# A change to a kernel

A Trainium2 kernel in raw Bass. Each change is traced through the code before it is run; then its result is given, and at the end why.

## The inputs

From the reference program:

~~~python
kernel_name = 'mk_conv_attn_hybrid_d2_conv_nchw256_r2_608108'
~~~

The reference program's inputs, by name, type and shape:

~~~text
x: float32 [8, 128, 32, 32]
L0_conv_wq: float32 [16, 128]
L0_conv_bq: float32 [16]
L0_conv_wk: float32 [16, 128]
L0_conv_bk: float32 [16]
L0_conv_wv: float32 [128, 128]
L0_conv_bv: float32 [128]
L1_attn_g_in_w: float32 [384, 128]
L1_attn_g_in_b: float32 [384]
L1_attn_g_out_w: float32 [128, 128]
L1_attn_g_out_b: float32 [128]
L1_attn_t_in_w: float32 [384, 128]
L1_attn_t_in_b: float32 [384]
L1_attn_t_out_w: float32 [128, 128]
L1_attn_t_out_b: float32 [128]
L1_attn_fus_w1: float32 [256, 256]
L1_attn_fus_b1: float32 [256]
L1_attn_fus_w2: float32 [128, 256]
L1_attn_fus_b2: float32 [128]
L1_attn_ffn_w1: float32 [256, 128]
L1_attn_ffn_b1: float32 [256]
L1_attn_ffn_w2: float32 [128, 256]
L1_attn_ffn_b2: float32 [128]
L1_attn_gn_g: float32 [128]
L1_attn_gn_b: float32 [128]
L1_attn_fn_g: float32 [128]
L1_attn_fn_b: float32 [128]
L1_ffn_gate_w: float32 [128, 8]
L1_ffn_gate_b: float32 [8]
L1_ffn_w1: float32 [8, 128, 512]
L1_ffn_b1: float32 [8, 512]
L1_ffn_w2: float32 [8, 512, 128]
L1_ffn_b2: float32 [8, 128]
~~~

## The kernel

This version passes the check below. Parts that the changes do not touch are left out, as marked.

~~~python
from contextlib import ExitStack
import numpy as np
import concourse.bass as bass
from concourse import mybir
F32 = mybir.dt.float32
BF16 = mybir.dt.bfloat16
U32 = mybir.dt.uint32
ALU = mybir.AluOpType
ACT = mybir.ActivationFunctionType
AX = mybir.AxisListType
P = 128
B = 8
N = 1024
C = 128
NT = N // P
HT = NT // 2
HN = N // 2
D = 16
HEADS = C // D
QH = 4
CG = 32
QUADS = HEADS // QH
# ... lines 23 to 26 left out
EPS = 1e-5
# ... lines 28 to 30 left out
KROWS = TERMS * D
KM = KROWS + 3
GROUPS = 2 * NT
TILES = GROUPS * QH
E = 8
CAP = (5 * B * N) // (4 * E)
CT = CAP // P
FF = 512
FC = FF // P
ROW = C + 4
NOWHERE = 1.0e6
STEP_UP = 20000.0
MAX_F32 = 3.4028234663852886e38
FAR = 64.0
ONEHOT_STEP = 6
ROUTE_STEPS = 23
NORM_STEPS = 5
SCRATCH_LOADS = 2 * B + E * CT // NT
# ... lines 49 to 73 left out
TAIL_USES = (
    [("o_tokens", q, h) for q in range(QUADS) for h in range(2)]
    + [("o_channels", w, h) for w in range(2) for h in range(2)]
    + [u for h in range(2) for u in [("fuse1", 0, h), ("fuse1", 1, h), ("fuse2", h)]]
    + [u for h in range(2) for u in [("x1_channels", h), ("ffn1", 0, h), ("ffn1", 1, h), ("ffn2", h)]]
# ... lines 79 to 84 stand in the diff
    "pv_group": [("pe", 1.0, 0.25)],
    "weights": [("sp", 3.0, 15.0), ("pe", 8.0, 0.2), ("dve", 8.0, 0.2), ("act", 0.1, 0.2)],
    "o_copy": [("act", 0.55, 0.2)],
# ... lines 88 to 127 left out
    "norm_t2": [("act", 1.6, 0.1)],
    "store_t2": [("sp", 0.4, 3.0)],
    "x1_channels": [("pe", 0.45, 0.3), ("act", 0.54, 0.1)],
    "n2_channels": [("pe", 0.45, 0.3), ("act", 0.54, 0.1)],
# ... lines 132 to 137 stand in the diff
TOGETHER = 0.05
GUARD_LANDS = 7.0
STACKS_LAND = 9.0
class Steps:
# ... lines 142 to 145 left out
    def add(self, chain, ahead, step, *before, banks=None, at=0.0):
        n = len(self.steps)
        deps = [(self.found[x], None) for x in before if x in self.found]
        held = None
        if banks:
            name, count = banks
            uses = self.uses.setdefault(name, [])
            if len(uses) >= count:
                held = uses[-count]
            uses.append(n)
        self.steps.append((chain, ahead, step, deps, held, at))
        self.found[ahead, step] = n
    def plan(self):
        parts, before = [], []
        part_of, last_in, early, ready = {}, {}, [], []
        for n, (chain, ahead, step, deps, held, from_) in enumerate(self.steps):
# ... lines 162 to 184 left out
        done, free, orders = {}, {}, {}
# ... lines 186 to 207 left out
TAIL_PS, MAX_PS, SCORE_PS = ("tail", 1), ("max", 3), ("score", 2)
def head_a(s, a, ps=HEAD_PS):
# ... lines 210 to 228 left out
def conv_half(s, a, h, ps=HEAD_PS):
# ... lines 230 to 235 left out
    for use in FIRST_CONV:
# ... lines 237 to 242 left out
def head_b(s, a, ps=HEAD_PS):
# ... lines 244 to 280 left out
def tail_a(s, a):
    for q in range(QUADS):
        for h in range(2):
            s.add("tail", a, ("o_tokens", q, h), (a, ("o_copy", q, h)), banks=TAIL_PS)
    s.add("tail", a, ("recall",), (a, ("keep",)), (a - 1, ("store_t2",)))
    for w in range(2):
        for h in range(2):
            s.add("tail", a, ("o_channels", w, h), (a, ("o_tokens", 1, 1)),
                  *([(a, ("local_out", NT // 2 - 1))] if w else []), banks=TAIL_PS)
    s.add("tail", a, ("bias",), (a, ("recall",)))
def tail_b(s, a):
    def hidden(name, h, *before):
        for m in range(2):
            s.add("tail", a, (name, m, h), *before, (a, (name, 0, h) if m else (name, 1, h - 1)), banks=TAIL_PS)
    def normed(name, after):
        for h in range(2):
            s.add("tail", a, ("stats_" + name, h), (a, (after, h)))
        for h in range(2):
            s.add("tail", a, ("norm_" + name, h), (a, ("stats_" + name, h)),
                  *([(a - 1, ("route",))] if name == "t2" else []))
            if name == "u":
                s.add("tail", a, ("affine_u", h), (a, ("norm_u", h)))
    for h in range(2):
        hidden("fuse1", h, (a, ("o_channels", 1, 1)))
        s.add("tail", a, ("fuse2", h), (a, ("fuse1", 1, h)), (a, ("bias",)), (a - 1, ("store_t2",)), banks=TAIL_PS)
    normed("u", "fuse2")
    for h in range(2):
        s.add("tail", a, ("x1_channels", h), (a, ("norm_u", h)), banks=TAIL_PS)
        hidden("ffn1", h, (a, ("x1_channels", h)))
        s.add("tail", a, ("ffn2", h), (a, ("ffn1", 1, h)), (a, ("affine_u", h)), banks=TAIL_PS)
    normed("v", "ffn2")
    normed("t2", "norm_v")
    s.add("tail", a, ("store_t2",), (a, ("norm_v", 1)))
    for h in range(2):
        s.add("tail", a, ("n2_channels", h), (a, ("norm_t2", h)), banks=TAIL_PS)
    s.add("tail", a, ("logits",), (a, ("n2_channels", 1)), banks=TAIL_PS)
    s.add("tail", a, ("ranks",), (a, ("logits",)), banks=TAIL_PS)
    s.add("tail", a, ("route",), (a, ("ranks",)))
def stacks(s, a, quad):
    s.add("stacks", a, ("global_stacks", quad), (a, ("split_low", 2)), (a - 1, ("score_tile", quad, TILES - 1)))
# ... lines 321 to 326 stand in the diff
    s.add("x", 0, ("weights",))
    head_a(s, 0, EARLY_PS)
    s.add("x", 1, ("load_x",), (0, ("conv_v", 1)))
# ... lines 330 to 337 left out
    for a in range(B):
# ... lines 339 to 352 left out
            maxima(s, a + 1, 0)
            stacks(s, a + 1, 1)
            values(s, a + 1)
# ... lines 356 to 363 stand in the diff
                  fn_b, gate_w, gate_b, w1, b1, w2, b2, out):
    x_b = x.rearrange("b c h w -> b c (h w)")
    out_b = out.rearrange("b c h w -> b c (h w)")
    parts_d = nc.dram_tensor("parts_d", [B, 3, 3, C, N], BF16).ap()
# ... lines 368 to 371 left out
    t2_d = nc.dram_tensor("t2_d", [B * N, C], F32).ap()
    rows_d = nc.dram_tensor("rows_d", [E * CAP, ROW], F32).ap()
    ctx = ExitStack()
    with ctx:
        def sb(name, shape, dt=F32):
            return ctx.enter_context(nc.sbuf_tensor(name, shape, dt))
        def sem(name):
            return ctx.enter_context(nc.semaphore(name))
        bank = [ctx.enter_context(nc.psum_tensor(f"bank{i}", [P, HN], F32)) for i in range(8)]
# ... lines 381 to 387 left out
        ones = sb("ones", [P, P])
        tri = sb("tri", [P, P])
        lmask = sb("lmask", [P, NT, WIN, LH])
        experts = sb("experts", [P, E])
        warm = sb("warm", [P, 1])
        half_pow = sb("half_pow", [P, HT])
# ... lines 394 to 399 left out
        fgT = sb("fgT", [P, 2 * C])
        flT = sb("flT", [P, 2 * C])
        f2T = sb("f2T", [P, 2, C])
        n1T = sb("n1T", [P, 2 * C])
        n2wT = sb("n2wT", [P, 2, C])
        gate = sb("gate", [P, E])
        cols = sb("cols", [P, 16])
        hcols = sb("hcols", [P, 16])
        b1c = sb("b1c", [P, E * FC])
        bc = sb("bc", [P, 10, C])
        gate_bc = sb("gate_bc", [P, E])
        BC = {n: i for i, n in enumerate(["bv", "gv", "lq", "lk", "lv", "fus_b2", "gn_g", "gn_b", "ffn_b2", "fn_g"])}
        fnb_bc = sb("fnb_bc", [P, C])
        gn_cols = sb("gn_cols", [P, 2])
# ... lines 414 to 418 left out
        cprob = sb("cprob", [P, NT, HN])
# ... lines 420 to 429 left out
        stats = sb("stats", [P, HT, 6])
# ... lines 431 to 443 left out
        o_raw = sb("o_raw", [P, QUADS, 2, HN])
        og_tok = sb("og_tok", [P, NT, QUADS, QH, D])
# ... lines 446 to 452 left out
        ol_tok = sb("ol_tok", [P, NT, C])
        t_old = sb("t_old", [P, NT, C])
        a_old = sb("a_old", [P, NT, C])
        y_cm = sb("y_cm", [P, 2, N])
        hid = sb("hid", [P, 2, N])
        tanh_t = sb("tanh_t", [P, HN])
        half_t = sb("half_t", [P, HN])
        x1 = sb("x1", [P, NT, C])
        stats2 = sb("stats2", [P, 2, HT, 6])
        mv2 = sb("mv2", [P, 2, 3, HT])
        rstd2 = sb("rstd2", [P, 2, HT])
        shift2 = sb("shift2", [P, 2, HT])
        rows = sb("rows", [P, NT, ROW])
        lg = sb("lg", [P, NT, E])
        lgm = sb("lgm", [P, NT])
        lge = sb("lge", [P, NT, E])
        cand = sb("cand", [P, NT, E])
        idx = sb("idx", [P, NT])
        onehot = sb("onehot", [P, NT, E])
        cum = sb("cum", [P, NT + 1, E])
        rank = sb("rank", [P, NT])
        over = sb("over", [P, NT])
        slot = sb("slot", [P, NT], U32)
        token_no = sb("token_no", [P, NT])
# ... lines 477 to 485 left out
        b2_e = [t_tok[:, k:k + 1, :] for k in range(2)]
        prob_e = [sb(f"prob_e{k}", [P, CT]) for k in range(2)]
        token_e = [sb(f"token_e{k}", [P, CT], U32) for k in range(2)]
# ... lines 489 to 494 stand in the diff
        consts_made = sem("consts_made")
        ident_made = sem("ident_made")
        const_step = sem("const_step")
# ... lines 498 to 502 left out
        scratch_zeroed = sem("scratch_zeroed")
# ... lines 504 to 520 left out
        gstacks_in = [sem(f"gstacks_in{q}") for q in range(QUADS)]
        max_full = sem("max_full")
        max_free = sem("max_free")
        guard_step = sem("guard_step")
        guard_in = [sem(f"guard_in{q}") for q in range(QUADS)]
# ... lines 526 to 528 left out
        o_copied = sem("o_copied")
# ... lines 530 to 535 left out
        ol_made = sem("ol_made")
        tail_full = sem("tail_full")
        tail_free = sem("tail_free")
        hid_made = sem("hid_made")
        bias_added = sem("bias_added")
# ... lines 541 to 543 left out
        normed = sem("normed")
        affine_step = sem("affine_step")
        rows_summed = sem("rows_summed")
        t_bias = sem("t_bias")
        x1_bias = sem("x1_bias")
        t2_made = sem("t2_made")
        t2_out = sem("t2_out")
        route_step = sem("route_step")
# ... lines 552 to 557 stand in the diff
        eb2_in = [sem(f"eb2_in{k}") for k in range(2)]
        ext_full = sem("ext_full")
        ext_free = sem("ext_free")
# ... lines 561 to 574 left out
        def after(eng, s, count):
            if not isinstance(count, int) or count > 0:
                eng.wait_ge(s, count)
# ... lines 578 to 589 left out
        def head_filled(eng, b, use):
            after(eng, head_full, head_turn(b, use) + 1)
# ... lines 592 to 595 left out
        def head_done(eng, b, use):
            k, n = head_seat(b, use)
            after(eng, head_free[k], n + 1)
        def conv_prob(b, h):
            if isinstance(b, int) and b == 0 and h == 1:
                return prob[:, :, :, :].rearrange("p a b c -> p (a b) c")
            return cprob[:, :, :]
        def tail_done(eng, b, use):
            after(eng, tail_free, tail_count(b, use) + 1)
# ... lines 605 to 614 stand in the diff
                steps[name](b, *args)
        BIAS_ROWS = ["conv", "gq", "gk", "go", "to", "fus0", "fus1", "ffn0", "ffn1"]
        COL = {n: i for i, n in enumerate(BIAS_ROWS)}
# ... lines 618 to 644 left out
        def _(sp):
# ... lines 646 to 717 left out
            def conv_guard(b):
                head_done(sp, b, ("conv_guard",))
                for s in range(3):
                    dst = cq_stack[KROWS + s:KROWS + s + 1, :].rearrange("a (t p) -> a t p", p=P)
                    sp.dma_start(dst, cneg_rows[s * NT:s * NT + NT, :]).then_inc(cguard_in, 16)
            def local_qkv(b, i):
# ... lines 724 to 727 left out
            def global_stacks(b, quad):
# ... lines 729 to 732 left out
                for r in range(TERMS):
                    for w, st, part in ((1, q_stack[quad], Q_PART[r]), (2, k_stack[quad], K_PART[r])):
                        src = parts_d[b, w, part].rearrange("(h d) n -> d h n", d=D)
                        sp.dma_start(st[D * r:D * r + D, :, :], src[:, quad * QH:(quad + 1) * QH, :])\
                          .then_inc(gstacks_in[quad], 16)
            def guard_rows(b, quad):
                after(sp, max_free, b * 2 * (TILES + 1) + (quad + 1) * (TILES + 1))
                for s in range(3):
                    dst = q_stack[quad][KROWS + s:KROWS + s + 1, :, :].rearrange("a h (t p) -> a (h t) p", p=P)
                    sp.dma_start(dst, gneg_rows[s * QH * NT:(s + 1) * QH * NT, :]).then_inc(guard_in[quad], 16)
            def local_dot(b, g):
# ... lines 744 to 751 left out
                sp.dma_start(ql_tok[:, :, :],
                             ql_d[b, 2 * g * P:(2 * g + 2) * P, :].rearrange("(i p) c -> p i c", p=P))\
                  .then_inc(kv_in, 16)
# ... lines 755 to 761 stand in the diff
            rows_v = rows_d.rearrange("(e t p) r -> e p t r", t=CT, p=P)
            def expert_rows(e):
                if e >= 2:
# ... lines 765 to 779 left out
            sp.wait_ge(rows_out, B * NT * 16)
# ... lines 781 to 785 left out
            for k in range(2):
                sp.wait_ge(ey_out[k], E // 2 * CT * 16)
# ... lines 788 to 793 left out
        def _(pool):
            last_slot = pool.to_reg(E * CAP - 1)
# ... lines 796 to 837 left out
            def wide(i, n=HT):
                return (bc[:, i, :] if isinstance(i, int) else i)[:, None, :].to_broadcast([P, n, C])
# ... lines 840 to 880 left out
            def local_sum(b, g):
# ... lines 882 to 888 left out
            def bias(b):
                after(pool, recalled, (b + 1) * 32)
                if b == 0:
                    pool.tensor_tensor(bc[:, BC["gn_b"], :], bc[:, BC["gn_b"], :], bc[:, BC["ffn_b2"], :], ALU.add)\
                        .then_inc(rows_summed, 1)
                pool.tensor_tensor(a_old[:, :, :], a_old[:, :, :], wide(BC["fus_b2"], NT), ALU.add)\
                    .then_inc(bias_added, 1)
                pool.tensor_tensor(t_old[:, :, :], t_old[:, :, :], wide(fnb_bc[:, :], NT), ALU.add).then_inc(t_bias, 1)
            def affine_u(b, h):
# ... lines 898 to 900 left out
                pool.tensor_tensor(a_old[:, t, :], x1[:, t, :], wide(BC["gn_g"]), ALU.mult).then_inc(affine_step, 1)
                after(pool, affine_step, b * 4 + h + 1)
                after(pool, rows_summed, 1)
                pool.tensor_tensor(a_old[:, t, :], a_old[:, t, :], wide(BC["gn_b"]), ALU.add).then_inc(x1_bias, 1)
            def norm_v(b, h):
                t = slice(HT * h, HT * h + HT)
                after(pool, normed, b * 6 + 2 + h + 1)
                pool.tensor_tensor(x1[:, t, :], x1[:, t, :], wide(BC["fn_g"]), ALU.mult).then_inc(affine_step, 1)
                after(pool, affine_step, b * 4 + 2 + h + 1)
                after(pool, t_bias, b + 1)
                pool.tensor_tensor(x1[:, t, :], x1[:, t, :], t_old[:, t, :], ALU.add).then_inc(t2_made, 1)
            def route(b):
                pool.wait_ge(scratch_zeroed, SCRATCH_LOADS * 16)
                after(pool, routed, b + 1)
                for i in range(NT):
# ... lines 916 to 924 stand in the diff
                        pool.wait_ge(ey_made[i * P // HN], e + 1)
                    pool.indirect_dma_start(t2_d, bass.IndirectOffsetOnAxis(ap=token_e[e % 2][:, i:i + 1], axis=0),
                                            y_e[e % 2][:, i, :], None, bounds_check=last_token, oob_is_err=False,
                                            compute_op=ALU.add).then_inc(ey_out[e % 2], 16)
        @block.tensor
        def _(pe):
            mm = nc.tensor.matmul
            def turn(dst, src, n=P, identity=None):
                return nc.tensor.transpose(dst, src, ident[0:n, 0:n] if identity is None else identity)
            def transpose_weight(i):
# ... lines 935 to 937 left out
                turn(max_ps[i % MAX_BANKS][:, 0:r], nat[0:r, i * C:(i + 1) * C], r).then_inc(weights_filled, 1)
# ... lines 939 to 943 left out
            def weights(b):
# ... lines 945 to 958 left out
            def x_tokens(b, h):
                ps, full = head_fill(pe, b, ("x_tokens", h))
# ... lines 961 to 1096 left out
            def fuse2(b, h):
                second(b, ("fuse2", h), h, f2T, b * 8 + 2 * h + 2)
            def ffn2(b, h):
                second(b, ("ffn2", h), h, n2wT, b * 8 + 4 + 2 * h + 2)
            def x1_channels(b, h):
# ... lines 1102 to 1106 left out
            def ffn1(b, m, h):
# ... lines 1108 to 1110 left out
            def n2_channels(b, h):
# ... lines 1112 to 1116 left out
            def logits(b):
# ... lines 1118 to 1122 left out
            def ranks(b):
                tail_fill_at(b, ("ranks",))
                after(pe, route_step, b * ROUTE_STEPS + ONEHOT_STEP)
# ... lines 1126 to 1138 stand in the diff
                    if c == 2:
                        pe.wait_ge(ext_free, e * 3 + 1)
                    elif e:
# ... lines 1142 to 1183 left out
        def _(act):
            def to(dst, src, **kw):
                return nc.scalar.activation(dst, src, ACT.Identity if kw else ACT.Copy, **kw)
# ... lines 1187 to 1252 left out
            def score_tile(b, quad, n):
# ... lines 1254 to 1257 left out
                nc.scalar.activation(prob[:, g % 2, h, :], score_ps[n % 2][:, :], ACT.Exp).then_inc(exp_made, 1)
            def o_copy(b, quad, h):
# ... lines 1260 to 1262 left out
                to(o_raw[:, quad, h, :], o_ps[:, :]).then_inc(o_copied, 1)
# ... lines 1264 to 1269 left out
            def o_channels(b, w, h):
                tail_wait(b, ("o_channels", w, h))
                to(y_cm[:, w, h * HN:(h + 1) * HN], tail_ps[:, :]).then_inc(tail_free, 1)
            def silu(b, use, count, bias):
# ... lines 1274 to 1277 left out
                to(half_t[:, :], tail_ps[:, :], bias=bias, scale=0.5).then_inc(tail_free, 1)
            def fuse1(b, m, h):
                silu(b, ("fuse1", m, h), 2 * h + m, hcols[:, 1 + m:2 + m])
            def ffn1(b, m, h):
                silu(b, ("ffn1", m, h), 4 + 2 * h + m, hcols[:, 3 + m:4 + m])
            def x1_channels(b, h):
                tail_wait(b, ("x1_channels", h))
                to(y_cm[:, 0, h * HN:(h + 1) * HN], tail_ps[:, :], scale=gn_cols[:, 0:1], bias=gn_cols[:, 1:2])\
                    .then_inc(tail_free, 1)
            def n2_channels(b, h):
                tail_wait(b, ("n2_channels", h))
                to(y_cm[:, 1, h * HN:(h + 1) * HN], tail_ps[:, :]).then_inc(tail_free, 1)
# ... lines 1290 to 1296 stand in the diff
                           n2_channels=n2_channels, ranks=ranks))
            def expert_columns(e):
                if e:
                    act.wait_ge(eh_full, e * FC * 3)
                for c, (lo, n) in enumerate(XT_CHUNKS):
                    act.wait_ge(ext_full, e * 3 + c + 1)
                    to(x_e[:, lo:lo + n], bank[c % 2][:, 0:n]).then_inc(ext_free, 1)
            def expert_hidden(e):
                for f in range(FC):
                    for c, (lo, n) in enumerate(XT_CHUNKS):
# ... lines 1307 to 1310 left out
                        nc.scalar.activation(hid_e[f][:, lo:lo + n], bank[2 + u % 4][:, 0:n], ACT.Relu,
                                             bias=b1c[:, e * FC + f:e * FC + f + 1]).then_inc(eh_free, 1)
# ... lines 1313 to 1317 left out
            with act.Fori(0, 2 * B // ENDS) as r:
                for k in range(ENDS):
                    act.wait_ge(fin_full[k], r + 1)
                    act.wait_ge(fin_out[k], r * 16)
                    to(fin_cm[k], bank[k][:, :]).then_inc(fin_made[k], 1)
# ... lines 1323 to 1325 left out
            for k in range(ENDS):
                act.wait_ge(fin_out[k], 2 * B // ENDS * 16)
        @block.vector
        def _(dve):
# ... lines 1330 to 1535 left out
            def ranks(b):
                n = b * ROUTE_STEPS
                k = [ONEHOT_STEP]
                def step(ins):
                    k[0] += 1
                    ins.then_inc(route_step, 1)
# ... lines 1542 to 1547 left out
                tail_wait(b, ("ranks",))
                tot = tail_ps[:, NT * E:2 * NT * E].rearrange("p (t e) -> p t e", e=E)
# ... lines 1550 to 1553 left out
                v.tensor_copy(cum[:, 0, :], cum[:, NT, :]).then_inc(tail_free, 1)
                step(v.tensor_tensor(cand[:, :, :], cand[:, :, :], onehot[:, :, :], ALU.mult))
                step(v.tensor_reduce(rank[:, :], cand[:, :, :], AX.X, ALU.add))
                step(v.tensor_scalar(over[:, :], rank[:, :], float(CAP), STEP_UP, ALU.is_gt, ALU.mult))
# ... lines 1558 to 1564 stand in the diff
                           ffn2=ffn2, stats_u=stats_u, stats_v=stats_v,
                           stats_t2=stats_t2, logits=logits, ranks=ranks))
            dve.wait_ge(consts_made, 2)
            for e in range(E):
# ... lines 1569 to 1576 left out
                for c, (lo, n) in enumerate(XT_CHUNKS):
# ... lines 1578 to 1581 left out
                    v.tensor_tensor(y, bank[6 + u % 2][:, 0:n].rearrange("p (t c) -> p t c", c=C),
                                    b2_e[k].to_broadcast([P, nt, C]), ALU.add).then_inc(ey_free, 1)
# ... lines 1584 to 1590 left out
                    v.tensor_scalar(odd[2], y, -MAX_F32, None, ALU.is_lt).then_inc(ey_odd[c], 1)
# ... lines 1592 to 1605 left out
def kernel(**inputs):
# ... lines 1607 to 1611 left out
    arrays, args = {}, []
    for name in _INS:
        a = _np.ascontiguousarray(inputs[name])
        arrays[f"in_{name}_dram"] = a
        args.append(nc.dram_tensor(f"in_{name}_dram", a.shape, _mybir.dt.from_np(a.dtype), kind="ExternalInput").ap())
    for i, (shape, dtype) in enumerate(_OUTS):
        dt = _mybir.dt.from_np(_np.dtype(dtype))
        args.append(nc.dram_tensor(f"out_{i}_dram", shape, dt, kind="ExternalOutput").ap())
# ... lines 1620 to 1622 left out
~~~

## The check

Each version is built for the chip and then run in the instruction-level simulator with its race detector on. The run must end, and the outputs must be finite and agree with the reference within bounds. A version can fail by a data race, a semaphore race, a deadlock, NaN or inf, wrong values, a read of memory that it has not written, or a refusal by the build. The simulator fills memory that was never written with NaN and refuses most reads of bytes that still belong to an earlier tile. The race detector takes semaphore waits and drains, with what follows from them, as order. Queue order serves between TensorE's matmuls and transposes, except in the row-tile case below; on another engine it does not order a compute instruction's write after an earlier compute instruction's read, whatever the distance. It also counts as data races, when nothing orders them, two engines on one PSUM bank and 32-partition quadrant, reads included; two matmuls from different row tiles of one tiling mode into one bank and quadrant; and two Pool instructions in which different Q7 cores both read or both write the same 16 partitions, the cores being counted from each operand's start partition. A wait on an engine's compute instruction covers its earlier compute instructions. Most reads of SBUF or PSUM bytes last written under another tensor's name are refused, padding included.

## Change 1, to the kernel above

~~~diff
--- before.py
+++ after.py
@@ -79,6 +79,13 @@
     + [("n2_channels", h) for h in range(2)] + [("logits",), ("ranks",)]
 )
 TAIL_TURN = {u: n for n, u in enumerate(TAIL_USES)}
+TAIL_COUNT = (B - 1) * (len(TAIL_USES) + 2) + 2
+END_USES = [("o_tokens", 0), ("o_channels", 1), ("o_tokens", 1), ("o_channels", 0), ("fuse1", 0), ("fuse1", 1),
+            ("fuse2",), ("x1_channels",), ("ffn1", 0), ("ffn1", 1), ("ffn2",), ("n2_channels",), ("logits",),
+            ("ranks",)]
+END_TURN = {u: n for n, u in enumerate(END_USES)}
+END_READERS = [2 if u[0] in ("fuse1", "ffn1") else 1 for u in END_USES]
+END_BANKS = [(1, 2), (3, 0)]
 TAIL_TURNS = len(TAIL_USES)
 PARTS = {
     "score_tile": [("pe", 0.22, 0.22), ("act", 0.54, 0.1)],
@@ -132,6 +139,24 @@
     "logits": [("pe", 1.75, 0.3), ("dve", 1.75, 0.2)],
     "ranks": [("pe", 0.4, 0.3), ("act", 0.3, 0.2), ("dve", 4.2, 0.2)],
     "route": [("pool", 10.2, 3.0)],
+    "end_o_tokens": [("pe", 0.46, 0.3), ("dve", 0.65, 0.1)],
+    "end_o_channels": [("pe", 0.45, 0.3), ("act", 0.54, 0.1)],
+    "end_fuse1": [("pe", 1.73, 0.3), ("act", 0.55, 0.1), ("dve", 1.25, 0.2)],
+    "end_fuse2": [("pe", 1.74, 0.3), ("dve", 0.6, 0.1)],
+    "end_stats": [("dve", 1.5, 0.1), ("pool", 1.1, 0.1)],
+    "end_norm_u": [("dve", 0.9, 0.1)],
+    "end_centre": [("dve", 0.9, 0.1)],
+    "end_affine_u": [("pool", 2.6, 0.1)],
+    "end_x1_channels": [("pe", 0.45, 0.3), ("act", 0.54, 0.1)],
+    "end_ffn1": [("pe", 0.88, 0.3), ("act", 0.55, 0.1), ("dve", 1.25, 0.2)],
+    "end_ffn2": [("pe", 1.74, 0.3), ("dve", 0.6, 0.1)],
+    "end_norm_v": [("dve", 0.9, 0.1)],
+    "end_store": [("sp", 0.4, 3.0)],
+    "end_norm_t2": [("dve", 0.9, 0.1)],
+    "end_n2_channels": [("pe", 0.45, 0.3), ("act", 0.54, 0.1)],
+    "end_logits": [("pe", 0.9, 0.3), ("dve", 1.6, 0.2)],
+    "end_ranks": [("pe", 0.3, 0.3), ("act", 0.3, 0.2), ("dve", 3.2, 0.2)],
+    "end_route": [("pool", 5.2, 3.0)],
 }
 BESIDES = {"pe": 0.0, "act": 0.0, "dve": 0.0, "pool": 0.0, "sp": 0.0}
 EARLIER = {"head": 0.0, "maxima": 5.0, "scores": 0.0, "tail": 0.0, "local": 1.0}
@@ -321,6 +346,36 @@
 def values(s, a):
     for h in range(2):
         s.add("tail", a, ("global_v", h), (a, ("a_channels", 1)), (a - 1, ("pv_group", 1, GROUPS - 1)), banks=TAIL_PS)
+def end_of_half(s, a, h):
+    chain, ps = f"end{h}", (f"end{h}", 2)
+    def add(name, *args, ps=None, before=()):
+        s.add(chain, a, ("end_" + name, h, *args), *before, banks=ps)
+    def done(name, *args):
+        return (a, ("end_" + name, h, *args))
+    add("o_tokens", 0, ps=ps, before=[(a, ("o_copy", 0, h)), (a, ("guard_rows", 1)), (a, ("local_qkv", NT - 1))])
+    add("o_channels", 1, ps=ps, before=[(a, ("local_out", NT // 2 - 1)), (a - 1, ("logits",))])
+    add("o_tokens", 1, ps=ps, before=[(a, ("o_copy", 1, h))])
+    add("o_channels", 0, ps=ps, before=[done("o_tokens", 0), done("o_tokens", 1), (a - 1, ("ffn1", 1, 1))])
+    for m in range(2):
+        add("fuse1", m, ps=ps, before=[done("o_channels", 0), done("o_channels", 1), (a - 1, ("ffn2", 1))])
+    add("fuse2", ps=ps, before=[done("fuse1", 1), (a, ("bias",)), (a - 1, ("store_t2",)), (a - 1, ("norm_t2", 1))])
+    add("stats", 0, before=[done("fuse2")])
+    add("norm_u", before=[done("stats", 0)])
+    add("affine_u", before=[done("norm_u")])
+    add("x1_channels", ps=ps, before=[done("norm_u")])
+    for m in range(2):
+        add("ffn1", m, ps=ps, before=[done("x1_channels")])
+    add("ffn2", ps=ps, before=[done("ffn1", 1), done("affine_u")])
+    add("stats", 1, before=[done("ffn2")])
+    add("centre", before=[done("ffn2")])
+    add("norm_v", before=[done("stats", 1), done("centre"), (a, ("bias",))])
+    add("store", before=[done("norm_v")])
+    add("stats", 2, before=[done("norm_v")])
+    add("norm_t2", before=[done("stats", 2), (a - 1, ("route",))])
+    add("n2_channels", ps=ps, before=[done("norm_t2")])
+    add("logits", ps=ps, before=[done("n2_channels")])
+    add("ranks", ps=ps, before=[done("logits")] + ([(a, ("end_ranks", 0))] if h else []))
+    add("route", before=[done("ranks")])
 def all_steps():
     s = Steps()
     s.add("x", 0, ("load_x",))
@@ -356,8 +411,10 @@
         if a + 2 < B:
             head_a(s, a + 2)
             conv_half(s, a + 2, 0)
-    tail_a(s, B - 1)
-    tail_b(s, B - 1)
+    s.add("tail", B - 1, ("recall",), (B - 1, ("keep",)), (B - 2, ("store_t2",)))
+    s.add("tail", B - 1, ("bias",), (B - 1, ("recall",)))
+    for h in range(2):
+        end_of_half(s, B - 1, h)
     return s.plan()
 def hybrid_kernel(nc, x, wq, bq, wk, bk, wv, bv, g_in_w, g_in_b, g_out_w, g_out_b, t_in_w, t_in_b, t_out_w,
                   t_out_b, fus_w1, fus_b1, fus_w2, fus_b2, ffn_w1, ffn_b1, ffn_w2, ffn_b2, gn_g, gn_b, fn_g,
@@ -489,6 +546,11 @@
         odd_e = hid[:, :, :].rearrange("p a b -> p (a b)")[:, 0:3 * HN].rearrange("p (k n) -> p k n", k=3).bitcast(U32)
         huge = sb("huge", [P, 3])
         zero_rows = lprod[0:PAD, 0, 0:2, :].rearrange("p a c -> p (a c)")
+        end_ps = [[bank[k] for k in END_BANKS[h]] for h in range(2)]
+        end_tanh = [[cprob[:, 2 * h + m, :] for m in range(2)] for h in range(2)]
+        end_half = [[cprob[:, 4 + 2 * h + m, :] for m in range(2)] for h in range(2)]
+        end_grecip = [sb(f"end_grecip{h}", [P, HT, QH]) for h in range(2)]
+        end_mv = [sb(f"end_mv{h}", [P, HT, 2]) for h in range(2)]
         nat = cprob[:, :, :].rearrange("p a b -> p (a b)")
         fin_tok = [m[:, HT * h:HT * h + HT, :] for m in (a_tok, t_old) for h in range(2)]
         fin_cm = [hid[:, k, h * HN:(h + 1) * HN] for k in range(2) for h in range(2)]
@@ -552,6 +614,24 @@
         lexpert = sem("lexpert")
         routed = sem("routed")
         rows_out = sem("rows_out")
+        end_full = [[sem(f"end_full{h}{k}") for k in range(2)] for h in range(2)]
+        end_free = [[sem(f"end_free{h}{k}") for k in range(2)] for h in range(2)]
+        end_recip = [sem(f"end_recip{h}") for h in range(2)]
+        end_linear = [sem(f"end_linear{h}") for h in range(2)]
+        end_hid = [sem(f"end_hid{h}") for h in range(2)]
+        end_step = [sem(f"end_step{h}") for h in range(2)]
+        end_var = [sem(f"end_var{h}") for h in range(2)]
+        end_rstd = [sem(f"end_rstd{h}") for h in range(2)]
+        end_centred = [sem(f"end_centred{h}") for h in range(2)]
+        end_normed = [sem(f"end_normed{h}") for h in range(2)]
+        end_bias = [sem(f"end_bias{h}") for h in range(2)]
+        end_affine = [sem(f"end_affine{h}") for h in range(2)]
+        end_t2 = [sem(f"end_t2{h}") for h in range(2)]
+        end_t2_out = sem("end_t2_out")
+        end_rows = [sem(f"end_rows{h}") for h in range(2)]
+        end_routing = [sem(f"end_routing{h}") for h in range(2)]
+        end_expert = [sem(f"end_expert{h}") for h in range(2)]
+        end_slots = [sem(f"end_slots{h}") for h in range(2)]
         erows_in = [sem(f"erows_in{k}") for k in range(2)]
         ew1_in = [sem(f"ew1_in{k}") for k in range(2)]
         ew2_in = [sem(f"ew2_in{k}") for k in range(2)]
@@ -605,10 +685,16 @@
         def tail_count(b, use):
             if use[0] == "global_v":
                 return (0 if isinstance(b, int) and b == 0 else (b - 1) * (TAIL_TURNS + 2) + 2) + use[1]
-            last = isinstance(b, int) and b == B - 1
-            return b * (TAIL_TURNS + 2) + (2 if last else 4) + TAIL_TURN[use]
+            return b * (TAIL_TURNS + 2) + 4 + TAIL_TURN[use]
         def max_bank(n):
             return n % MAX_BANKS
+        def end_filled(eng, h, *use):
+            n = END_TURN[use]
+            eng.wait_ge(end_full[h][n % 2], n // 2 + 1)
+            return end_ps[h][n % 2], end_free[h][n % 2]
+        def end_done(eng, h, *use):
+            n = END_TURN[use]
+            eng.wait_ge(end_free[h][n % 2], sum(END_READERS[n % 2:n + 1:2]))
         orders = all_steps()
         def walk(name_, steps):
             for b, (name, *args) in orders[name_]:
@@ -755,7 +841,12 @@
             def store_t2(b):
                 after(sp, t2_made, (b + 1) * 2)
                 sp.dma_start(t2_d.rearrange("(b t p) c -> b p t c", t=NT, p=P)[b], x1[:, :, :]).then_inc(t2_out, 16)
-            walk("sp", dict(load_x=load_x, weights=weights, keep=keep, recall=recall, split_low=split_low, conv_stacks=conv_stacks,
+            def end_store(b, h):
+                t = slice(HT * h, HT * h + HT)
+                sp.wait_ge(end_t2[h], 1)
+                sp.dma_start(t2_d.rearrange("(b t p) c -> b p t c", t=NT, p=P)[b, :, t, :], x1[:, t, :])\
+                    .then_inc(end_t2_out, 16)
+            walk("sp", dict(end_store=end_store, load_x=load_x, weights=weights, keep=keep, recall=recall, split_low=split_low, conv_stacks=conv_stacks,
                           conv_guard=conv_guard, local_qkv=local_qkv, global_stacks=global_stacks,
                           guard_rows=guard_rows,
                           local_dot=local_dot, store_t2=store_t2))
@@ -916,9 +1007,28 @@
                     pool.indirect_dma_start(rows_d, bass.IndirectOffsetOnAxis(ap=slot[:, i:i + 1], axis=0),
                                             rows[:, i, :], None, bounds_check=last_slot, oob_is_err=False)\
                         .then_inc(rows_out, 16)
-            walk("pool", dict(stats_t=stats_t, local_dot=local_dot, local_sum=local_sum, bias=bias, stats_u=stats_u,
+            def end_affine_u(b, h):
+                t = slice(HT * h, HT * h + HT)
+                pool.wait_ge(end_normed[h], 1)
+                end_done(pool, h, "fuse2")
+                pool.tensor_tensor(a_old[:, t, :], x1[:, t, :], wide(BC["gn_g"]), ALU.mult).then_inc(end_affine[h], 1)
+                pool.wait_ge(end_affine[h], 1)
+                pool.wait_ge(rows_summed, 1)
+                pool.tensor_tensor(a_old[:, t, :], a_old[:, t, :], wide(BC["gn_b"]), ALU.add).then_inc(end_bias[h], 1)
+            def end_stats(b, h, k):
+                pool.wait_ge(end_var[h], k + 1)
+                pool.tensor_tensor(rstd2[:, h, :], end_mv[h][:, :, 1], half_pow[:, :], ALU.pow).then_inc(end_rstd[h], 1)
+            def end_route(b, h):
+                pool.wait_ge(scratch_zeroed, SCRATCH_LOADS * 16)
+                pool.wait_ge(end_slots[h], 1)
+                for i in range(HT * h, HT * h + HT):
+                    pool.indirect_dma_start(rows_d, bass.IndirectOffsetOnAxis(ap=slot[:, i:i + 1], axis=0),
+                                            rows[:, i, :], None, bounds_check=last_slot, oob_is_err=False)\
+                        .then_inc(rows_out, 16)
+            walk("pool", dict(end_stats=end_stats, end_affine_u=end_affine_u, end_route=end_route, stats_t=stats_t, local_dot=local_dot, local_sum=local_sum, bias=bias, stats_u=stats_u,
                             affine_u=affine_u, stats_v=stats_v, norm_v=norm_v, stats_t2=stats_t2, route=route))
-            pool.wait_ge(t2_out, B * 16)
+            pool.wait_ge(t2_out, (B - 1) * 16)
+            pool.wait_ge(end_t2_out, 2 * 16)
             for e in range(E):
                 for i in range(CT):
                     if i * P % HN == 0:
@@ -1126,13 +1236,95 @@
                 oh = onehot[:, :, :].rearrange("p t e -> p (t e)")
                 mm(tail_ps[:, 0:NT * E], tri[:, :], oh, start=True, stop=True)
                 mm(tail_ps[:, NT * E:2 * NT * E], ones[:, :], oh, start=True, stop=True).then_inc(tail_full, 1)
-            walk("pe", dict(weights=weights, x_tokens=x_tokens, conv_qk=conv_qk, conv_v=conv_v, conv_max=conv_max,
+            def end_fill(h, *use):
+                n = END_TURN[use]
+                if n >= 2:
+                    end_done(pe, h, *END_USES[n - 2])
+                elif END_BANKS[h][n] == 0:
+                    head_done(pe, B - 1, ("local_qkv", NT - 1))
+                else:
+                    pe.wait_ge(max_free, B * 2 * (TILES + 1))
+                return end_ps[h][n % 2], end_full[h][n % 2]
+            def end_o_tokens(b, h, quad):
+                ps, full = end_fill(h, "o_tokens", quad)
+                pe.wait_ge(o_copied, b * 4 + quad * 2 + h + 1)
+                for i in range(HT):
+                    last = turn(ps[:, i * P:(i + 1) * P], o_raw[:, quad, h, i * P:(i + 1) * P])
+                last.then_inc(full, 1)
+            def end_o_channels(b, h, w):
+                ps, full = end_fill(h, "o_channels", w)
+                if w == 1:
+                    pe.wait_ge(ol_made, (b + 1) * 4)
+                else:
+                    for quad in range(QUADS):
+                        end_done(pe, h, "o_tokens", quad)
+                for i in range(HT):
+                    t = HT * h + i
+                    src = og_tok[:, t, :, :, :].rearrange("p q h d -> p (q h d)") if w == 0 else ol_tok[:, t, :]
+                    last = turn(ps[:, i * P:(i + 1) * P], src)
+                last.then_inc(full, 1)
+            def end_fuse1(b, h, m):
+                ps, full = end_fill(h, "fuse1", m)
+                end_done(pe, h, "o_channels", 1)
+                mm(ps[:, :], flT[:, m * C:(m + 1) * C], y_cm[:, 1, h * HN:(h + 1) * HN], start=True, stop=False)
+                end_done(pe, h, "o_channels", 0)
+                mm(ps[:, :], fgT[:, m * C:(m + 1) * C], y_cm[:, 0, h * HN:(h + 1) * HN], start=False, stop=True)\
+                    .then_inc(full, 1)
+            def end_second(h, use, w, count):
+                ps, full = end_fill(h, use)
+                pe.wait_ge(end_hid[h], count)
+                for i in range(HT):
+                    t = HT * h + i
+                    for k in range(2):
+                        last = mm(ps[:, i * C:(i + 1) * C], hid[:, k, t * P:(t + 1) * P], w[:, k, :],
+                                  start=(k == 0), stop=(k == 1))
+                last.then_inc(full, 1)
+            def end_fuse2(b, h):
+                end_second(h, "fuse2", f2T, 2)
+            def end_x1_channels(b, h):
+                ps, full = end_fill(h, "x1_channels")
+                pe.wait_ge(end_normed[h], 1)
+                for i in range(HT):
+                    last = turn(ps[:, i * P:(i + 1) * P], x1[:, HT * h + i, :])
+                last.then_inc(full, 1)
+            def end_ffn1(b, h, m):
+                ps, full = end_fill(h, "ffn1", m)
+                end_done(pe, h, "x1_channels")
+                mm(ps[:, :], n1T[:, m * C:(m + 1) * C], y_cm[:, 0, h * HN:(h + 1) * HN],
+                   start=True, stop=True).then_inc(full, 1)
+            def end_ffn2(b, h):
+                end_second(h, "ffn2", n2wT, 4)
+            def end_n2_channels(b, h):
+                ps, full = end_fill(h, "n2_channels")
+                pe.wait_ge(end_rows[h], 1)
+                for i in range(HT):
+                    last = turn(ps[:, i * P:(i + 1) * P], rows[:, HT * h + i, 0:C])
+                last.then_inc(full, 1)
+            def end_logits(b, h):
+                ps, full = end_fill(h, "logits")
+                end_done(pe, h, "n2_channels")
+                for i in range(HT):
+                    last = mm(ps[:, i * E:(i + 1) * E], y_cm[:, 1, (HT * h + i) * P:(HT * h + i + 1) * P], gate[:, :],
+                              start=True, stop=True)
+                last.then_inc(full, 1)
+            def end_ranks(b, h):
+                ps, full = end_fill(h, "ranks")
+                pe.wait_ge(end_routing[h], ONEHOT_STEP)
+                oh = onehot[:, HT * h:HT * h + HT, :].rearrange("p t e -> p (t e)")
+                mm(ps[:, 0:HT * E], tri[:, :], oh, start=True, stop=True)
+                mm(ps[:, HT * E:2 * HT * E], ones[:, :], oh, start=True, stop=True).then_inc(full, 1)
+            walk("pe", dict(end_o_tokens=end_o_tokens, end_o_channels=end_o_channels, end_fuse1=end_fuse1,
+                          end_fuse2=end_fuse2, end_x1_channels=end_x1_channels, end_ffn1=end_ffn1, end_ffn2=end_ffn2,
+                          end_n2_channels=end_n2_channels, end_logits=end_logits, end_ranks=end_ranks, weights=weights, x_tokens=x_tokens, conv_qk=conv_qk, conv_v=conv_v, conv_max=conv_max,
                           conv_guard=conv_guard, conv_exp=conv_exp, conv_pv=conv_pv, a_channels=a_channels,
                           global_qk=global_qk, local_qkv=local_qkv, global_v=global_v, max_tile=max_tile,
                           guard=guard, score_tile=score_tile, pv_group=pv_group, o_tokens=o_tokens,
                           o_channels=o_channels, fuse1=fuse1, fuse2=fuse2, x1_channels=x1_channels, ffn1=ffn1,
                           ffn2=ffn2, n2_channels=n2_channels, logits=logits, ranks=ranks))
-            after(pe, tail_free, B * (TAIL_TURNS + 2))
+            after(pe, tail_free, TAIL_COUNT)
+            for h in range(2):
+                for use in END_USES[-2:]:
+                    end_done(pe, h, *use)
             def expert_columns(e):
                 pe.wait_ge(erows_in[e % 2], e // 2 * 16 + 16)
                 for c, (lo, n) in enumerate(XT_CHUNKS):
@@ -1290,7 +1482,32 @@
             def ranks(b):
                 after(act, route_step, b * ROUTE_STEPS + 2)
                 nc.scalar.activation(lge[:, :, :], lg[:, :, :], ACT.Exp).then_inc(lexpert, 1)
-            walk("act", dict(weights=weights, split=split, norm_t=norm_t, norm_u=norm_u, norm_v=norm_v, norm_t2=norm_t2,
+            def end_o_channels(b, h, w):
+                ps, free = end_filled(act, h, "o_channels", w)
+                tail_done(act, b - 1, ("logits",) if w else ("ffn1", 1, 1))
+                to(y_cm[:, w, h * HN:(h + 1) * HN], ps[:, :]).then_inc(free, 1)
+            def end_tanh_of(h, use, m, bias):
+                ps, free = end_filled(act, h, use, m)
+                nc.scalar.activation(end_tanh[h][m], ps[:, :], ACT.Tanh, bias=bias, scale=0.5).then_inc(free, 1)
+            def end_fuse1(b, h, m):
+                head_filled(act, b, ("conv_pv", NT - 1))
+                end_tanh_of(h, "fuse1", m, hcols[:, 1 + m:2 + m])
+            def end_x1_channels(b, h):
+                ps, free = end_filled(act, h, "x1_channels")
+                to(y_cm[:, 0, h * HN:(h + 1) * HN], ps[:, :], scale=gn_cols[:, 0:1], bias=gn_cols[:, 1:2])\
+                    .then_inc(free, 1)
+            def end_ffn1(b, h, m):
+                act.wait_ge(end_hid[h], m + 1)
+                end_tanh_of(h, "ffn1", m, hcols[:, 3 + m:4 + m])
+            def end_n2_channels(b, h):
+                ps, free = end_filled(act, h, "n2_channels")
+                to(y_cm[:, 1, h * HN:(h + 1) * HN], ps[:, :]).then_inc(free, 1)
+            def end_ranks(b, h):
+                t = slice(HT * h, HT * h + HT)
+                act.wait_ge(end_routing[h], 2)
+                nc.scalar.activation(lge[:, t, :], lg[:, t, :], ACT.Exp).then_inc(end_expert[h], 1)
+            walk("act", dict(end_o_channels=end_o_channels, end_fuse1=end_fuse1, end_x1_channels=end_x1_channels,
+                           end_ffn1=end_ffn1, end_n2_channels=end_n2_channels, end_ranks=end_ranks, weights=weights, split=split, norm_t=norm_t, norm_u=norm_u, norm_v=norm_v, norm_t2=norm_t2,
                            x_tokens=x_tokens, conv_qk=conv_qk, conv_guard=conv_guard, conv_exp=conv_exp,
                            a_channels=a_channels, global_qk=global_qk, score_tile=score_tile, o_copy=o_copy,
                            local_max=local_max, o_channels=o_channels, fuse1=fuse1, x1_channels=x1_channels, ffn1=ffn1,
@@ -1558,7 +1775,124 @@
                 step(v.scalar_tensor_tensor(rank[:, :], idx[:, :], float(CAP), rank[:, :], ALU.mult, ALU.add))
                 v.scalar_tensor_tensor(slot[:, :], rank[:, :], -1.0, over[:, :], ALU.add, ALU.add).then_inc(routed, 1)
                 assert k[0] == ROUTE_STEPS, k[0]
-            walk("dve", dict(weights=weights, split=split, split_low=split_low, conv_v=conv_v, conv_max=conv_max, conv_guard=conv_guard, conv_pv=conv_pv,
+            def end_o_tokens(b, h, quad):
+                ps, free = end_filled(dve, h, "o_tokens", quad)
+                ps = ps[:, :].rearrange("p (t h c) -> p t h c", h=QH, c=CG)
+                v.reciprocal(end_grecip[h][:, :, :], ps[:, :, :, D]).then_inc(end_recip[h], 1)
+                dve.wait_ge(end_recip[h], quad + 1)
+                v.tensor_tensor(og_tok[:, HT * h:HT * h + HT, quad, :, :], ps[:, :, :, 0:D],
+                                end_grecip[h][:, :, :, None].to_broadcast([P, HT, QH, D]), ALU.mult).then_inc(free, 1)
+            def end_silu(h, use, m, bias, n):
+                ps, free = end_filled(dve, h, use, m)
+                if n == 0:
+                    head_filled(dve, B - 1, ("conv_pv", NT - 1))
+                    tail_done(dve, B - 2, ("ffn2", 1))
+                v.tensor_scalar(end_half[h][m], ps[:, :], 0.5, bias, ALU.mult, ALU.add).then_inc(free, 1)
+                end_done(dve, h, use, m)
+                v.scalar_tensor_tensor(hid[:, m, h * HN:(h + 1) * HN], end_tanh[h][m], 1.0, end_half[h][m],
+                                       ALU.add, ALU.mult).then_inc(end_hid[h], 1)
+            def end_fuse1(b, h, m):
+                end_silu(h, "fuse1", m, hcols[:, 1 + m:2 + m], m)
+            def end_ffn1(b, h, m):
+                end_silu(h, "ffn1", m, hcols[:, 3 + m:4 + m], 2 + m)
+            def end_residual(h, use):
+                t = slice(HT * h, HT * h + HT)
+                ps, free = end_filled(dve, h, use)
+                v.tensor_tensor(x1[:, t, :], ps[:, :].rearrange("p (t c) -> p t c", c=C), a_old[:, t, :], ALU.add)\
+                    .then_inc(free, 1)
+                end_done(dve, h, use)
+            end_steps = [0, 0]
+            def end_next(h, ins):
+                end_steps[h] += 1
+                ins.then_inc(end_step[h], 1)
+                dve.wait_ge(end_step[h], end_steps[h])
+            def end_stats(b, h, k):
+                if k == 2:
+                    dve.wait_ge(end_t2[h], 1)
+                for i in range(HT):
+                    last = v.bn_stats(stats2[:, h, i, :], x1[:, HT * h + i, :])
+                end_next(h, last)
+                for i in range(HT):
+                    last = v.bn_aggr(end_mv[h][:, i, :], stats2[:, h, i, :])
+                end_next(h, last)
+                v.tensor_scalar(end_mv[h][:, :, 1], end_mv[h][:, :, 1], EPS, None, ALU.add).then_inc(end_var[h], 1)
+            def end_normalise(h, k, dst):
+                dve.wait_ge(end_rstd[h], k + 1)
+                for i in range(HT):
+                    last = v.tensor_scalar(dst[:, i, 0:C], x1[:, HT * h + i, :], end_mv[h][:, i, 0:1],
+                                           rstd2[:, h, i:i + 1], ALU.subtract, ALU.mult)
+                return last
+            def end_fuse2(b, h):
+                dve.wait_ge(bias_added, b + 1)
+                after(dve, t2_out, b * 16)
+                after(dve, normed, b * 6)
+                end_residual(h, "fuse2")
+            def end_norm_u(b, h):
+                end_normalise(h, 0, x1[:, HT * h:HT * h + HT, :]).then_inc(end_normed[h], 1)
+            def end_ffn2(b, h):
+                dve.wait_ge(end_bias[h], 1)
+                end_residual(h, "ffn2")
+            def end_centre(b, h):
+                dve.wait_ge(end_step[h], 4)
+                for i in range(HT * h, HT * h + HT):
+                    last = v.scalar_tensor_tensor(x1[:, i, :], x1[:, i, :], end_mv[h][:, i - HT * h, 0:1],
+                                                  bc[:, BC["fn_g"], :], ALU.subtract, ALU.mult)
+                last.then_inc(end_centred[h], 1)
+            def end_norm_v(b, h):
+                dve.wait_ge(end_centred[h], 1)
+                dve.wait_ge(end_rstd[h], 2)
+                dve.wait_ge(t_bias, b + 1)
+                for i in range(HT * h, HT * h + HT):
+                    last = v.scalar_tensor_tensor(x1[:, i, :], x1[:, i, :], rstd2[:, h, i - HT * h:i - HT * h + 1],
+                                                  t_old[:, i, :], ALU.mult, ALU.add)
+                last.then_inc(end_t2[h], 1)
+            def end_norm_t2(b, h):
+                dve.wait_ge(rows_out, b * NT * 16)
+                end_normalise(h, 2, rows[:, HT * h:HT * h + HT, :]).then_inc(end_rows[h], 1)
+            end_routes = [0, 0]
+            def end_route_step(h, ins):
+                end_routes[h] += 1
+                ins.then_inc(end_routing[h], 1)
+                dve.wait_ge(end_routing[h], end_routes[h])
+            def end_logits(b, h):
+                t = slice(HT * h, HT * h + HT)
+                ps, free = end_filled(dve, h, "logits")
+                wide = lambda a: a.to_broadcast([P, HT, E])
+                v.tensor_tensor(lg[:, t, :], ps[:, 0:HT * E].rearrange("p (t e) -> p t e", e=E),
+                                wide(gate_bc[:, None, :]), ALU.add).then_inc(free, 1)
+                end_done(dve, h, "logits")
+                end_route_step(h, v.tensor_reduce(lgm[:, t], lg[:, t, :], AX.X, ALU.max))
+                end_route_step(h, v.tensor_tensor(lg[:, t, :], lg[:, t, :], wide(lgm[:, t, None]), ALU.subtract))
+                end_route_step(h, v.tensor_scalar(cand[:, t, :], lg[:, t, :], 0.0, FAR, ALU.is_lt, ALU.mult))
+                end_route_step(h, v.tensor_tensor(cand[:, t, :], cand[:, t, :], wide(experts[:, None, :]), ALU.add))
+                end_route_step(h, v.tensor_reduce(idx[:, t], cand[:, t, :], AX.X, ALU.min))
+                end_route_step(h, v.tensor_tensor(onehot[:, t, :], wide(experts[:, None, :]), wide(idx[:, t, None]),
+                                                  ALU.is_equal))
+                assert end_routes[h] == ONEHOT_STEP
+            def end_ranks(b, h):
+                t = slice(HT * h, HT * h + HT)
+                dve.wait_ge(end_expert[h], 1)
+                v.tensor_copy(rows[:, t, C + 1], token_no[:, t])
+                end_route_step(h, v.tensor_reduce(lgm[:, t], lge[:, t, :], AX.X, ALU.add))
+                end_route_step(h, v.reciprocal(rows[:, t, C], lgm[:, t]))
+                ps, free = end_filled(dve, h, "ranks")
+                tot = ps[:, HT * E:2 * HT * E].rearrange("p (t e) -> p t e", e=E)
+                for i in range(HT):
+                    k = HT * h + i
+                    end_route_step(h, v.tensor_tensor(cum[:, k + 1, :], cum[:, k, :], tot[:, i, :], ALU.add))
+                v.tensor_tensor(cand[:, t, :], cum[:, t, :], ps[:, 0:HT * E].rearrange("p (t e) -> p t e", e=E), ALU.add)\
+                    .then_inc(free, 1)
+                end_done(dve, h, "ranks")
+                end_route_step(h, v.tensor_tensor(cand[:, t, :], cand[:, t, :], onehot[:, t, :], ALU.mult))
+                end_route_step(h, v.tensor_reduce(rank[:, t], cand[:, t, :], AX.X, ALU.add))
+                end_route_step(h, v.tensor_scalar(over[:, t], rank[:, t], float(CAP), STEP_UP, ALU.is_gt, ALU.mult))
+                end_route_step(h, v.scalar_tensor_tensor(rank[:, t], idx[:, t], float(CAP), rank[:, t],
+                                                         ALU.mult, ALU.add))
+                v.scalar_tensor_tensor(slot[:, t], rank[:, t], -1.0, over[:, t], ALU.add, ALU.add)\
+                    .then_inc(end_slots[h], 1)
+            walk("dve", dict(end_o_tokens=end_o_tokens, end_fuse1=end_fuse1, end_fuse2=end_fuse2, end_norm_u=end_norm_u,
+                           end_stats=end_stats, end_centre=end_centre, end_ffn1=end_ffn1, end_ffn2=end_ffn2, end_norm_v=end_norm_v, end_norm_t2=end_norm_t2,
+                           end_logits=end_logits, end_ranks=end_ranks, weights=weights, split=split, split_low=split_low, conv_v=conv_v, conv_max=conv_max, conv_guard=conv_guard, conv_pv=conv_pv,
                            stats_t=stats_t, local_qkv=local_qkv, global_v=global_v,
                            max_tile=max_tile, guard=guard, guard_rows=guard_rows, o_tokens=o_tokens, local_max=local_max,
                            local_sum=local_sum, local_out=local_out, fuse1=fuse1, ffn1=ffn1, fuse2=fuse2,
~~~

### Trace

1. The hunks in order.
- Constants: `TAIL_COUNT`, `END_USES` (14 uses), `END_READERS`, `END_BANKS = [(1, 2), (3, 0)]`.
- `PARTS`: cost rows for the `end_*` steps.
- `end_of_half`, `all_steps`: batch 7's tail becomes `recall`, `bias` and two half chains.
- Buffers: `end_ps` on banks 1, 2 (h = 0) and 3, 0 (h = 1); `end_tanh`, `end_half` alias `cprob`; new `end_grecip`, `end_mv`.
- 39 new semaphores.
- `tail_count` loses `last`; `end_filled`, `end_done` added.
- SP: `end_store` into `t2_d`.
- Pool: `end_affine_u`, `end_stats`, `end_route`; final `t2_out` wait split.
- PE: ten `end_*` steps, `end_fill`, new closing waits.
- ACT: six steps, two of them through `end_tanh_of`.
- DVE: the `end_*` steps, two of them through `end_silu`.

2. Is `TAIL_COUNT` right? `TAIL_USES` has 4 + 4 + 6 + 8 + 2 + 2 = 26 entries, so the constant is 7 × 28 + 2 = 198. The `global_v` uses number 2 × 8 = 16 and seven tails give 182, together 198. For b = 6, `ranks` has count 168 + 4 + 25 = 197, done at 198. The sum matches.

3. Seat arithmetic. Even turns 0 to 12 are `o_tokens 0`, `o_tokens 1`, `fuse1 0`, `fuse2`, `ffn1 0`, `ffn2`, `logits`, with readers 1, 1, 2, 1, 2, 1, 1 and running totals 1, 2, 4, 5, 7, 8, 9. Odd turns 1 to 13 are `o_channels 1`, `o_channels 0`, `fuse1 1`, `x1_channels`, `ffn1 1`, `n2_channels`, `ranks`, with readers 1, 1, 2, 1, 2, 1, 1 and the same totals. `end_filled` waits for `n // 2 + 1`: turn 4 waits for 3, turn 13 for 7. `end_fill` at n ≥ 2 waits until turn n − 2 of the same seat is read in full. Each single-reader use has one `.then_inc(free, 1)`, each `fuse1` and `ffn1` use has two. TensorE never overwrites a seat that is still being read.

4. First fills. For h = 0, turns 0 and 1 (banks 1, 2) and h = 1, turn 0 (bank 3) wait for `max_free` ≥ 8 × 2 × 65 = 1040; `guard_rows` for b = 7, quad 1 waits for 910 + 130 = 1040, the same value. Bank 0 waits on `head_done(pe, B - 1, ("local_qkv", NT - 1))`. The lines that bind `max_ps` and the head seats to banks are left out.

5. The two readers of turn 4, h = 0, `("fuse1", 0)`, on bank 1. TensorE ends with `.then_inc(full, 1)`, which takes `end_full[0][0]` to 3.
- ACT, `end_fuse1`: `head_filled(act, b, ("conv_pv", NT - 1))`, then `end_filled(act, h, use, m)`, then `nc.scalar.activation(end_tanh[h][m], ps[:, :], ACT.Tanh, ...)`.
- DVE, `end_silu`: `end_filled(dve, h, use, m)`, for n = 0 also `head_filled` and `tail_done(dve, B - 2, ("ffn2", 1))`, then `v.tensor_scalar(end_half[h][m], ps[:, :], 0.5, bias, ALU.mult, ALU.add)`.

Both read `ps[:, :]`: all 128 partitions and 512 columns of the bank.

6. Does any wait order these two reads? DVE's waits before its read are on `end_full` (TensorE), `head_full` and `tail_free` of batch 6, all raised without the tanh of this turn. The wait that covers the tanh is `end_done(dve, h, use, m)`, `end_free[0][0]` ≥ 4, and it stands after the `tensor_scalar`; it protects the product's reads of `end_tanh` and `end_half`, not this read of the bank. In the other direction ACT waits on `head_full` and `end_full` only, and that fill follows free ≥ 2, the `o_tokens 1` reader, not the `tensor_scalar`. Neither read follows from the other. In the passing `silu` the half term comes from `to(half_t[:, :], tail_ps[:, :], bias=bias, scale=0.5)` on ACT; the change moves that read to a second engine.

7. The Trainium skill, in "PSUM — Partial Sum Buffer", states that a ScalarE read and a VectorE read on one bank and quadrant at once raise a collision and mostly return wrong data. The check counts two engines on one bank and quadrant as a data race, reads included. The pair of step 5 is such a race, on every schedule, because no line orders it.

8. The other trips repeat it. Turn 5 (`fuse1 1`) has the same waits minus the n = 0 pair. Turns 8 and 9 (`ffn1`): ACT adds `act.wait_ge(end_hid[h], m + 1)`, met by the `fuse1` products, which protects the overwrite of `end_tanh` and says nothing about DVE's read of this turn. That gives 4 turns × 2 halves = 8 unordered pairs.

9. Does a semaphore race come earlier? `end_free` takes increments from ACT and DVE, but waits are at the totals 1, 2, 4, 5, 7, 8, 9; the values 3 and 6, which either reader could supply, are never waited for. `rows_out`: `end_norm_t2` waits for 7 × 8 × 16 = 896. For h = 1, could `end_route` of h = 0 already be adding to the count? Those DMAs follow `end_slots[0]`, which follows DVE's own h = 0 wait for 896, so all 896 come from batches 0 to 6. `end_t2_out` is waited for only at its full 32.

10. Build legality. `cprob[:, 2h + m, :]` and `cprob[:, 4 + 2h + m, :]` reach index 7 of 8. Each new DVE instruction has at most one PSUM input. No new Pool operand is in PSUM. Semaphore growth is 39 against the 256 on the core, of which some are reserved; the full list is left out, so the total cannot be formed. The SBUF growth is 2 × 64 + 2 × 32 bytes per partition.

11. Remaining places, briefly.
- `end_centre` waits for `end_step[h]` ≥ 4, the second `bn_aggr`; `end_stats` 1 is added first in the chain, and how `plan` orders a chain is left out.
- `end_grecip[h]` for quad 1: fill of turn 2 follows free ≥ 1, the quad 0 product, so the overwrite is ordered.
- `end_mv`: the k = 1 `bn_aggr` follows `ffn2`, which follows `end_normed`; k = 2 follows `end_t2`, after `end_rstd` ≥ 2.
- `cum[:, 0, :]` was carried by batch 6's `v.tensor_copy(cum[:, 0, :], cum[:, NT, :])`; h = 1 starts from `cum[:, 4, :]`, written under a waited step of h = 0.
- `v.tensor_copy(rows[:, t, C + 1], token_no[:, t])` reads `token_no`, whose per-batch update is left out.

12. Weighing. The counts of steps 2 to 4 and 9 hold, and the printed lines show no refusal or cycle. The certain fault is the unordered ACT and DVE read of one `end_ps` bank, first met at the first `end_fuse1` of batch 7, ahead of the routing and of any output comparison. The forecast is a data race on a PSUM bank.

Verdict before the run: it fails with a data race (chance of passing: 5 in 100).

### Result

The version failed with a data race.

~~~text
PsumBankConflict: PSUM bank conflict (core 0): DVE READ(bank1) and the earlier Activation READ(bank1) both use PSUM bank 1, partitions 0-31, and nothing orders them: the earlier instruction is Activation instruction #1763 and engine DVE is only synchronized with Activation instructions through #1762.
Prior Instruction I-15820 : ACT Activation wait:S[end_full00]>=3 out=[dt.float32@cprob_set:[[4096, 128], [1, 512]]] in=[dt.float32@bank1_set:[[512, 128], [1, 512]], dt.float32@hcols_set+1:[[16, 128], [1, 1]], 0.5, 0] func=ActivationFunctionType.Tanh  update:S[end_free00]++1
Current Instruction I-21107 : DVE TensorScalarPtr wait:S[tail_free]>=194 out=[dt.float32@cprob_set+2048:[[4096, 128], [1, 512]]] in=[dt.float32@bank1_set:[[512, 128], [1, 512]], 0.5, dt.float32@hcols_set+1:[[16, 128], [1, 1]]] op0=AluOpType.mult reverse0=False op1=AluOpType.add reverse1=False apply_transpose=False is_tensor_scalar_addr=False is_scalar_tensor_tensor=False is_tensor_tensor_scan=False negate_second_output=False  update:S[end_free00]++1
~~~

## Trying a fix

Step 6 of the trace found this. The message's `end_full00` ≥ 3 is ACT's tanh on bank 1 and `tail_free` ≥ 194 is DVE's `tensor_scalar`; neither read waits for the other. DVE has to wait for `end_free` one short of the turn's total, on all turns of step 8.

~~~diff
--- before.py
+++ after.py
@@ -1788,4 +1788,6 @@
                     head_filled(dve, B - 1, ("conv_pv", NT - 1))
                     tail_done(dve, B - 2, ("ffn2", 1))
+                turn = END_TURN[use, m]
+                dve.wait_ge(free, sum(END_READERS[turn % 2:turn + 1:2]) - 1)
                 v.tensor_scalar(end_half[h][m], ps[:, :], 0.5, bias, ALU.mult, ALU.add).then_inc(free, 1)
                 end_done(dve, h, use, m)
~~~

The new waits are at 3 for `fuse1` and 6 for `ffn1`. DVE's own increment comes after the wait, so only the tanh can complete the count, and it is ordered before the half read. DVE already needed the tanh for its next product, so no new wait cycle arises. The risk is a later fault that the stop hid: buffer reuse by the experts or a left-out closing count. The printed lines favour a pass. Chance of passing: 72 in 100.

The patched version passed the check.

The run confirms that the added wait, at 3 for `fuse1` and 6 for `ffn1`, orders the two reads, and that no later fault was hidden; the patched version was not run on a chip. The patch cures the fault on all eight pairs with one added wait, whose count the line above it prepares. It gives up the overlap of the ACT and DVE reads of one bank, which was itself the fault; the half term stays on DVE and both half chains remain.

## Why change 1 failed

The rule comes from the check and from the Trainium skill's "PSUM — Partial Sum Buffer": two engines on one bank and quadrant must be ordered, reads included. Before the change `silu` made the half term on ACT from `tail_ps`. Its tanh line is left out; if ACT made the tanh from that fill too, as the walk suggests, no second engine read it.

A chip could be harmed (not run): both reads wait for the same fill and nothing keeps them apart, and that page reports a collision error and mostly wrong data when such reads overlap.

The trace in hindsight. Steps 5 to 7 decided it, and they hold. Step 4 rested on left-out bank bindings, step 10 on the left-out semaphore list, step 11 on the left-out `plan` order and `token_no` update. The patched version leaves all of those lines, and the cost rows that `plan` reads, unchanged, and it passed, so for the order it ran the check settles these doubts as harmless. The seven further pairs of step 8 were not reported by any run; the same added wait orders them.

To carry over. When a change lets two engines use one PSUM bank and quadrant, reads included, check that one access is ordered after the other's completion, directly or through a chain of waits; a shared wait on the fill, or a wait placed after the access, does not order them.
